# A change to a kernel

A Trainium2 kernel in raw Bass. Each change is traced through the code before it is run; then its result is given, and at the end why.

## The inputs

From the reference program:

~~~python
kernel_name = 'mk_vit_tower_postln_d2_tok_img256_r4_8ef08d'
~~~

The reference program's inputs, by name, type and shape:

~~~text
x: float32 [64, 1, 84, 84]
L0_tok_W: float32 [7, 64]
L0_tok_b: float32 [64]
L0_attn_Q: float32 [64, 64]
L0_attn_K: float32 [64, 64]
L0_attn_V: float32 [64, 64]
L0_ffn_Wr: float32 [64, 8]
L0_ffn_br: float32 [8]
L0_ffn_W1: float32 [8, 64, 64]
L0_ffn_b1: float32 [8, 64]
L0_ffn_g1: float32 [8, 64]
L0_ffn_be1: float32 [8, 64]
L0_ffn_m1: float32 [8, 64]
L0_ffn_v1: float32 [8, 64]
L0_ffn_W2: float32 [8, 64, 64]
L0_ffn_b2: float32 [8, 64]
L0_ffn_g2: float32 [8, 64]
L0_ffn_be2: float32 [8, 64]
L0_ffn_m2: float32 [8, 64]
L0_ffn_v2: float32 [8, 64]
L0_ffn_Wo: float32 [8, 64, 64]
L0_ffn_bo: float32 [8, 64]
L1_attn_E: float32 [64, 256]
L1_attn_Dx: float32 [256, 64]
L1_attn_Dy: float32 [256, 64]
L1_ffn_W_gat: float32 [64, 16]
L1_ffn_att_src: float32 [4, 4]
L1_ffn_att_dst: float32 [4, 4]
L1_ffn_b_gat: float32 [16]
L1_ffn_ln_gamma: float32 [16]
L1_ffn_ln_beta: float32 [16]
L1_ffn_W1: float32 [4, 64, 128]
L1_ffn_b1: float32 [4, 128]
L1_ffn_W2: float32 [4, 128, 64]
L1_ffn_b2: float32 [4, 64]
L1_ffn_edge_index: int32 [2, 262144]
~~~

## The kernel

This version passes the check below. Parts that the changes do not touch are left out, as marked.

~~~python
from contextlib import ExitStack
import numpy as np
import concourse.bass as bass
from concourse import mybir
ALU = mybir.AluOpType
ACT = mybir.ActivationFunctionType
F32 = mybir.dt.float32
BF16 = mybir.dt.bfloat16
I32 = mybir.dt.int32
AX_X = mybir.AxisListType.X
B, IMG = 64, 84
T, D = 64, 64
NTOK = B * T
P = 128
# ... lines 15 to 33 left out
RUN = 2
# ... lines 35 to 38 left out
SORTED = 256
SHIFT = SORTED.bit_length() - 1
RB = SORTED // 16
EARLY_SORT = 14
ALWAYS = 10
ASKED = ((10,), (11, 12), (13, 14, 15))
SENT = 16 * ALWAYS
# ... lines 46 to 81 left out
def shape_constants():
# ... lines 83 to 96 left out
    return {
# ... lines 98 to 103 left out
        "c_later": np.triu(np.ones((P, P), np.float32), 1),
# ... lines 105 to 111 left out
    def then(self, ins):
        self.mark(ins)
        self.wait()
# ... lines 115 to 120 left out
    def mark(self, ins):
        ins.then_inc(self.sem, 1)
        self.n += 1
        return self.n
# ... lines 125 to 128 left out
    st = ExitStack()
    st.sb = lambda name, shape, dt=F32: st.enter_context(nc.sbuf_tensor(name, shape, dt))
    st.sem = lambda name: new_semaphore(nc, G, name)
    return st
def new_semaphore(nc, G, name):
    G.semaphores.append(nc.alloc_semaphore(name=name))
# ... lines 135 to 139 left out
    G.semaphores = []
LG = 4
LC = NC // LG
class LayerNorm:
# ... lines 144 to 154 left out
    def vector(self, dve):
        self.add_squares(dve)
        self.sum_ready_for_act(dve)
        self.scale(dve)
# ... lines 159 to 168 left out
    def scale(self, dve):
# ... lines 170 to 181 left out
    def root(self, act, eps):
        act.wait_ge(self.sum_ready, 1)
        act.activation(self.std[:, :], self.sum[:, :], ACT.Sqrt, bias=eps, scale=1.0 / D).then_inc(self.std_ready, 1)
# ... lines 185 to 187 left out
def centre(dve, own, x, total, shape):
    own.then(dve.tensor_reduce(total, x, AX_X, ALU.add))
    own.then(dve.scalar_tensor_tensor(out=x, in0=total.unsqueeze(len(shape) - 1).to_broadcast(shape), scalar=-1.0 / D,
# ... lines 191 to 195 left out
class ToFeatures:
    def __init__(self, st, name, src, dst, ready, bank0=0):
# ... lines 198 to 203 left out
    def tensor(self, pe, G):
        for g in range(NG):
            pe.wait_ge(self.ready, g + 1)
            for i in range(CPT):
                c = g * GC + 2 * i
                ins = pe.transpose(self.bank(G, g)[:, i * P:(i + 1) * P],
                                   self.src[:, c:c + 2, :].rearrange("p c d -> p (c d)"), G.ident[:, :])
# ... lines 211 to 224 left out
def tokens_and_counts(nc, G, A):
    with stage(nc, G) as st:
# ... lines 227 to 236 left out
        W = SPREAD // 2
        hot = [st.sb(f"dst_one_hot{u}", [P, W // RUN, P, RUN], BF16) for u in range(2)]
        spare = hot[1][:, :, :, :].rearrange("p b v i -> p (b v i)")
# ... lines 240 to 242 left out
        zero = st.sb("zero_weights", [P, P], BF16)
# ... lines 244 to 275 left out
        with nc.Block() as block:
            @block.sync
            def _(sp):
# ... lines 279 to 285 left out
                sp.dma_start(G.ident[:, :], A["c_ident"]).then_inc(c_in, 16)
            @block.scalar
            def _(act):
# ... lines 289 to 309 left out
                def signs_of(q):
# ... lines 311 to 313 left out
                    for k in range(SIGNS):
                        ins = act.activation(hot[q % 2][:, :, 64 + HOTS + k, :], x, ACT.Sign, bias=edge[:, k:k + 1])
# ... lines 316 to 337 left out
            def _(pe):
# ... lines 339 to 352 left out
                def embed(j):
                    if j == 7:
                        pe.wait_ge(h_act, 1)
                    for v in range(NOP):
                        y = Y[:, v, :, :].rearrange("w (r u b) i -> w u r (b i)", u=2, b=2)
                        for u in range(2):
                            ins = pe.matmul(G.bank[1 + j % 7][rows_of(u), 0:NTOK // 16], Wj[:, j * NOP + v, :],
                                            y[:, u, :, :], start=(v == 0), stop=(v == NOP - 1),
                                            skip_group_check=True)
                    ins.then_inc(h_mm, 1)
                def count(u):
                    for e in range(0, W, PAIR):
                        b, i = e // RUN, e % RUN
                        ins = pe.matmul(G.bank[0][:, 0:P], hot[u][:, b, 0:64, i:i + PAIR],
                                        hot[u][:, b, 64:P, i:i + PAIR], start=False, stop=True,
                                        skip_group_check=True)
# ... lines 369 to 372 left out
                pe.matmul(G.bank[0][:, 0:P], zero[:, :], zero[:, :], start=True, stop=True)
                pe.wait_ge(hot_s, 1)
                pe.wait_ge(signs_s, 1)
                count(0)
                for j in range(4, 8):
                    embed(j)
                for q in range(1, NS):
                    pe.wait_ge(hot_s, q + 1)
                    pe.wait_ge(signs_s, q + 1)
                    count(q % 2)
# ... lines 383 to 389 left out
            def _(dve):
                o = Steps(dve, own)
                dve.memset(zero[:, :], 0.0).then_inc(zero_s, 1)
# ... lines 393 to 422 left out
                def one_hots(q):
                    for half_of, at, values in ((hi, 0, 64), (lo, 64, HOTS)):
                        x = half_of[:, q * W:(q + 1) * W].rearrange("p (b i) -> p b i", i=RUN)
                        for v in range(values):
                            ins = dve.tensor_scalar(hot[q % 2][:, :, at + v, :], x, float(v), None, ALU.is_equal)
# ... lines 428 to 476 left out
def scatter_last_batch(G, A, pool, scat, rounds):
    m, n = rounds_to_scatter(G, pool)
    for j in rounds:
        with pool.If(m - n * RB > j - RB):
            scatter_round(G, A, pool, j, scat)
def wait_for_scatter(G, pool, scat, rounds):
    m, n = rounds_to_scatter(G, pool)
    for j in rounds:
        with pool.If(m - n * RB > j - RB):
            if j == rounds[-1]:
                pool.wait_ge(scat, 256 * len(rounds))
            else:
                with pool.If(m - n * RB < j + 2 - RB):
                    pool.wait_ge(scat, 256 * (j - rounds[0] + 1))
class Experts0Weights:
    def __init__(self, st):
# ... lines 493 to 503 left out
        self.scale = st.sb("e0_a2_diagonal", [P, NPAIR, P])
        self.bias = st.sb("e0_b2_by_expert", [P, NPAIR, EXP0])
        self.ones = st.sb("e0_ones", [P, P])
# ... lines 507 to 533 left out
    def constants(self, dve):
        dve.memset(self.eps[:, :], BN_EPS).then_inc(self.var_s, 1)
        o = self.steps = Steps(dve, self.own)
        o.mark(dve.memset(self.ones[:, :], 1.0))
        o.mark(dve.memset(self.bias[:, :, :], 0.0))
        dve.wait_ge(self.loaded, 192)
        centre(dve, o, self.Wo[:, :, :, :].rearrange("p u q d -> p (u q) d"),
               self.Wo_sum[:, :, :].rearrange("p u q -> p (u q)"), [P, 2 * NPAIR, D])
        centre(dve, o, self.bo[:, :].unsqueeze(1), self.bo_sum[:, :], [EXP0, 1, D])
    def fold(self, dve, ident):
        o = self.steps
        dve.wait_ge(self.std_s, 2)
        for i in "12":
            x = {n: self.par[n + i][:, :] if i == "1" else self.par[n + i][:, :, :].rearrange("p u q -> p (u q)")
                 for n in ("b", "g", "be", "m", "A", "B", "t")}
            o.then(dve.reciprocal(x["A"], x["t"]))
            o.then(dve.tensor_tensor(x["A"], x["A"], x["g"], ALU.mult))
            o.then(dve.tensor_tensor(x["B"], x["b"], x["m"], ALU.subtract))
            o.then(dve.tensor_tensor(x["B"], x["B"], x["A"], ALU.mult))
            o.then(dve.tensor_tensor(x["B"], x["B"], x["be"], ALU.add))
        o.mark(dve.tensor_scalar(self.par["low2"][:, :, :], self.par["B2"][:, :, :], -1.0, None, ALU.mult))
        for q in range(NPAIR):
            o.mark(dve.tensor_scalar(self.scale[:, q, :], ident[:, :], self.par["A2"][:, 0, q:q + 1], None, ALU.mult))
            for e in range(2):
                o.mark(dve.tensor_copy(self.bias[rows_of(e), q, 2 * q + e:2 * q + e + 1],
                                       self.par["B2"][rows_of(e), 0, q:q + 1]))
        o.wait()
def attention0_sort_and_experts0(nc, G, A):
    w = G.e0
    with stage(nc, G) as st:
        Qw = st.sb("q_w", [D, D])
        Kw = st.sb("k_w", [D, D])
        IV = st.sb("ident_v", [P, 2 * D])
        IVs = st.sb("ident_v_sum", [P, 2])
        iv_s = st.sem("ident_v_centred")
        GT = st.sb("g_t", [P, D])
        Z = st.sb("z_then_h1", [P, NTOK // 2])
        SE = st.sb("scores_and_probs_t_then_h2w", [P, 2 * NC * P])
        S = SE[:, 0:NC * P].rearrange("p (c t) -> p c t", t=P)
        ET = SE[:, NC * P:2 * NC * P].rearrange("p (c t) -> p c t", t=P)
        HVP = st.sb("h_and_v_then_places", [P, NC * 2 * D])
        HV = HVP[:, :].rearrange("p (c f) -> p c f", f=2 * D)
        other = st.sb("other_image", [P, P])
        nmax = st.sb("neg_max", [P, NC])
        rmax = st.sb("row_max", [P, NC])
        rsum = st.sb("row_sum", [P, NC])
        rinv = st.sb("row_inv", [P, NC])
        R = st.sb("rows_sum", [P, NC, D])
        par_in = st.sem("attn0_params_in")
        g_mm = st.sem("g_mm")
        g_kept = st.sem("g_kept")
        z_mm, z_act, hv_mm, hv_act = st.sem("z_mm"), st.sem("z_kept"), st.sem("hv_mm"), st.sem("hv_kept")
        s_mm, s_max, s_neg, s_exp = st.sem("scores_mm"), st.sem("scores_max"), st.sem("scores_neg"), st.sem("probs")
        t_mm, t_act = st.sem("probs_turned"), st.sem("probs_t_kept")
        ao_mm = st.sem("attn_out_mm")
        own_a = st.sem("attn0_dve_steps")
        half_of_s = SE[:, 0:NC * D].rearrange("p (c d) -> p c d", d=D)
        ln0 = LayerNorm(st, "ln0", R, G.tm, half_of_s)
        tf0 = ToFeatures(st, "ln0_turn", G.tm, G.hT, ln0.normed)
        iota = G.iota[:, 0:P]
        later = st.sb("later", [P, P], BF16)
# ... lines 595 to 601 stand in the diff
        full_i = st.sb("bin_raw_i", [P, SORTED], I32)
        bin_i = st.sb("bin_i", [P, SORTED], I32)
        hi_i = st.sb("key_high_i", [P, SORTED], I32)
        lo_i = st.sb("key_low_i", [P, SORTED], I32)
        pad = st.sb("pad_f", [P, SORTED])
        pad_i = st.sb("pad_i", [P, SORTED], I32)
        bin_f = st.sb("bin_f", [P, SORTED])
        bin_b = st.sb("bin_twice_bf16", [P, SORTED, 2], BF16)
        cont = st.sb("same_bin_as_before", [P, SORTED])
        pos = st.sb("place_in_run", [P, SORTED])
        rank = st.sb("rank_f", [P, SORTED])
        hi_f, lo_f = st.sb("key_high_f", [P, SORTED]), st.sb("key_low_f", [P, SORTED])
        rank_i = st.sb("rank_i", [P, SORTED], I32)
        hot = G.hot
        tmax = st.sb("bin_max", [P, 1])
        tmx = st.sb("bin_max_all", [P, 1])
        p_i = st.sb("parts_i", [P, 1], I32)
        r_f = st.sb("rounds_f", [P, 1])
        r_g = st.sb("groups_f", [P, 1])
        asked = st.sb("asked_f", [P, NCH])
        over = st.sb("more_than_sent", [P, 2])
        iota_s, c_in, none_s, none_in = st.sem("iota_s"), st.sem("later_in"), st.sem("empty_ready"), st.sem("emptied")
        tri_s, own0, own, hot_s = (st.sem("triangles"), st.sem("sort_dve_setup"), st.sem("sort_dve_steps"),
                                   st.sem("bin_one_hots"))
        rank_mm, read_s, sum_mm = st.sem("rank_mm"), st.sem("ranks_read"), st.sem("totals_mm")
        idx_s, scat, free = st.sem("slot_index_ready"), st.sem("slots_written"), st.sem("slot_buffers_free")
        asked_s = st.sem("scatter_rounds_ready")
        cnt_s, cmax_s, seen = st.sem("bin_counted"), st.sem("bin_max_ready"), st.sem("slot_index_seen")
        seen_dve, scat_last = st.sem("sort_dve_seen"), st.sem("slots_written_last")
        PER = 512
        cand, both = G.keys[:, 0:CAND], G.keys[:, :]
        feat = st.sb("e0_feat", [P, 2, T])
        gate = st.sb("e0_gate", [P, EXP0])
        gm = st.sb("e0_gate_max", [P, 1])
        gs = st.sb("e0_gate_sum", [P, 1])
        gi = st.sb("e0_gate_inv", [P, 1])
        gT = st.sb("e0_gate_t", [EXP0, P])
        bo2 = st.sb("e0_bo_and_b2", [EXP0, D])
        H1 = Z[:, :].rearrange("p (a u t) -> p a u t", a=2, u=2)
        H2w = SE[:, :].rearrange("p (a u q t) -> p a u q t", a=2, u=2, q=NPAIR)
        place = HVP[:, 0:6 * TILE].bitcast(BF16).rearrange("p (a t r) -> p a t r", a=SEND_BUFS, t=SEND)
        RT = HVP[:, 6 * TILE:7 * TILE]
        wrep = HVP[:, 7 * TILE:8 * TILE].rearrange("p (u q f) -> p u q f", u=2, q=NPAIR)
        keyed = st.sb("rank_prod_then_keyed", [P, SEND_BUFS, 2, SEND, P], BF16)
        prod = keyed[:, 0, :, :, :].rearrange("p k t b -> p (k t b)").bitcast(F32).rearrange("p (t b) -> p t b", b=P)
        later_f = keyed[:, 1, 0, 0:2, :].rearrange("p t b -> p (t b)").bitcast(F32)
        bias_kept = st.sb("e0_bias", [P, D])
        sent_low = st.sb("sent_low", [P, SENT_RANKS])
        mean_sq = st.sb("mean_square_of_ln1", [P, NC])
        own_e = st.sem("e0_dve_steps")
        feat_s, log_mm, neg_s, exp_s = st.sem("e0_feat_s"), st.sem("e0_log_mm"), st.sem("e0_neg"), st.sem("e0_exp")
        gate_s, gT_mm, gT_s, rep_mm = (st.sem("e0_gate_s"), st.sem("e0_gt_mm"), st.sem("e0_gt_s"), st.sem("e0_rep_mm"))
        a2_mm, w2_s, bo_mm, bo_s, bias_mm, tm_s = (st.sem("e0_a2_rows"), st.sem("e0_w2_scaled"), st.sem("e0_bo_mm"),
                                                  st.sem("e0_bo_kept"), st.sem("e0_bias_mm"), st.sem("e0_tokens_biased"))
        l1_mm, l1_s, l2_mm, gw_s, o_mm, o_s = (st.sem("e0_l1_mm"), st.sem("e0_l1_relu"), st.sem("e0_l2_mm"),
                                               st.sem("e0_gated"), st.sem("e0_out_mm"), st.sem("e0_out_kept"))
        folded, kept_s = st.sem("e0_weights_folded"), st.sem("e0_bias_kept")
        rt_mm, rt_s = st.sem("e0_out_by_feature_mm"), st.sem("e0_out_by_feature_kept")
        made_s, sent_s = st.sem("places_made"), st.sem("places_sent")
        ln1 = LayerNorm(st, "ln1", R, G.tm, half_of_s)
        tf1 = ToFeatures(st, "ln1_turn", G.tm, G.hT, ln1.normed)
        N = NG * NPAIR
        LOOKED, MADE = ALWAYS, SENT // SEND
        out_bank = (6, 7, 2, 3)
# ... lines 666 to 672 stand in the diff
        def full_batches(eng):
            return eng.value_load(G.full_batches[0:1, 0:1], min_val=0, max_val=EW // SORTED - 1)
        with nc.Block() as block:
            @block.gpsimd
            def _(pool):
                pool.iota(G.iota[:, :], [[1, SENT_RANKS]], base=0, channel_multiplier=0,
                          allow_small_or_imprecise_dtypes=True).then_inc(iota_s, 1)
                pool.wait_ge(none_in, 16)
                early = full_batches(pool)
                with pool.If(early > 0):
                    with pool.Fori(0, early) as b:
                        pool.wait_ge(idx_s, b + 1)
                        pool.sem_inc(seen, 1)
                        for j in range(RB):
                            scatter_round(G, A, pool, j, scat)
                        pool.wait_ge(scat, b * (16 * SORTED) + 16 * SORTED)
                        pool.sem_inc(free, 1)
                pool.wait_ge(cnt_s, 1)
                pool.partition_all_reduce(tmx[:, :], tmax[:, :], P, bass.bass_isa.ReduceOp.max).then_inc(cmax_s, 1)
                pool.wait_ge(asked_s, 1)
                scatter_last_batch(G, A, pool, scat_last, range(0, RB))
                wait_for_scatter(G, pool, scat_last, range(0, RB))
            @block.sync
            def _(sp):
                sp.dma_start(Qw[:, :], A["L0_attn_Q"]).then_inc(par_in, 16)
                sp.dma_start(Kw[:, :], A["L0_attn_K"]).then_inc(par_in, 16)
                for u in range(2):
                    sp.dma_start(IV[rows_of(u), 0:D], A["c_ident"][0:D, 0:D]).then_inc(par_in, 16)
                    sp.dma_start(IV[rows_of(u), D:2 * D], A["L0_attn_VT"]).then_inc(par_in, 16)
                sp.dma_start(other[:, :], A["c_other"]).then_inc(par_in, 16)
                sp.dma_start(later_f[:, :], A["c_later"]).then_inc(c_in, 16)
                w.load(A, sp)
                sp.wait_ge(none_s, 1)
                sp.dma_start(A["slots"].rearrange("(p s) o -> p (s o)", p=P)[:, 0:PART], none[:, :]).then_inc(none_in, 16)
                sp.wait_ge(none_in, 16)
            @block.tensor
            def _(pe):
                def layer1(n):
                    g, q = n // NPAIR, n % NPAIR
                    if n >= 2:
                        pe.wait_ge(l1_s, 2 * (n - 1))
                    for u in range(2):
                        r = rows_of(u)
                        pe.matmul(G.bank[2 * (n % 2) + u][:, :], w.W1[r, q, :], G.hT[r, g * TILE:(g + 1) * TILE],
                                  start=True, stop=True).then_inc(l1_mm, 1)
                def layer2(n):
                    q = n % NPAIR
                    if n == 0:
                        pe.wait_ge(w2_s, 1)
                    else:
                        pe.wait_ge(gw_s, 2 * n)
                    for u in range(2):
                        pe.wait_ge(l1_s, 2 * n + u + 1)
                        for e in range(2):
                            ins = pe.matmul(G.bank[4 + u][rows_of(e ^ u), :], w.W2[rows_of(e), q, :],
                                            H1[rows_of(e), n % 2, u, :], start=True, stop=True, skip_group_check=True)
                        ins.then_inc(l2_mm, 1)
# ... lines 730 to 736 stand in the diff
                        for k in range(2):
                            ins = pe.matmul(sent[:, k * SENT_RANKS:(k + 1) * SENT_RANKS], keyed[:, q % SEND_BUFS, k, i, :],
                                            place[:, q % SEND_BUFS, i, :], start=False, stop=(t == SENT - 1),
                                            skip_group_check=True)
                    ins.then_inc(sent_s, 1)
                def out(g):
                    pe.wait_ge(gw_s, 2 * NPAIR * (g + 1))
                    if g >= 1:
                        pe.wait_ge(o_s, g)
                    for q in range(NPAIR):
                        for u in range(2):
                            ins = pe.matmul(G.bank[6][rows_of(u), :], w.Wo[:, u, q, :], H2w[:, g % 2, u, q, :],
                                            start=(q == 0), stop=(q == NPAIR - 1), skip_group_check=True)
                    ins.then_inc(rt_mm, 1)
                def to_tokens(g):
                    pe.wait_ge(rt_s, g + 1)
                    for i in range(CPT):
                        ins = pe.transpose(G.bank[6][:, i * P:(i + 1) * P], RT[:, i * P:(i + 1) * P], G.ident[:, :])
                    ins.then_inc(o_mm, 1)
                def add(weights, x, start=False):
                    return pe.matmul(count, weights, x, start=start, stop=True, skip_group_check=True)
                def count_round(j, b):
# ... lines 759 to 769 stand in the diff
                                    skip_group_check=True)
                ins.then_inc(g_mm, 1)
                pe.wait_ge(g_kept, 1)
                for g in range(NG):
                    for u in range(2):
                        r = rows_of(u)
                        ins = pe.matmul(G.bank[4 + g][r, :], GT[r, :], G.hT[r, g * TILE:(g + 1) * TILE],
                                        start=True, stop=True, skip_group_check=True)
                    ins.then_inc(z_mm, 1)
                for g in range(NG):
                    pe.wait_ge(z_act, NG if g >= 2 else g + 1)
                    for i in range(CPT):
                        c = slice((g * CPT + i) * P, (g * CPT + i + 1) * P)
                        for u in range(2):
                            r = rows_of(u)
                            ins = pe.matmul(G.bank[2 * g + u][:, i * P:(i + 1) * P], Z[r, c], G.hT[r, c],
                                            start=True, stop=True)
                    ins.then_inc(s_mm, 1)
                pe.wait_ge(iv_s, 2)
                for g in range(NG):
                    pe.wait_ge(s_max, (g + 1) * GC)
                    for i in range(CPT):
                        c = slice((g * CPT + i) * P, (g * CPT + i + 1) * P)
                        for u in range(2):
                            r = rows_of(u)
                            ins = pe.matmul(G.bank[2 * g + u][:, i * P:(i + 1) * P], G.hT[r, c], IV[r, :],
                                            start=True, stop=True)
                    ins.then_inc(hv_mm, 1)
                for k in range(NT):
                    pe.wait_ge(s_exp, (k + 1) * CPT)
                    if k >= 6:
                        pe.wait_ge(t_act, k - 5)
                    else:
                        pe.wait_ge(hv_act, 2 * (k // 2) + 2)
                    for i in range(CPT):
                        ins = pe.transpose(G.bank[k % 6][:, i * P:(i + 1) * P], S[:, k * CPT + i, :], G.ident[:, :])
                    ins.then_inc(t_mm, 1)
                pe.wait_ge(hv_act, NT)
                for k in range(4):
                    pe.wait_ge(t_act, 2 * k + 2)
                    for i in range(8):
                        c = 8 * k + i
                        ins = pe.matmul(G.bank[out_bank[k]][:, i * D:(i + 1) * D], ET[:, c, :], HV[:, c, D:2 * D],
                                        start=True, stop=True)
                    ins.then_inc(ao_mm, 1)
                pe.wait_ge(ln0.x_ready, 2)
                pe.wait_ge(tri_s, 2)
                pe.matmul(G.bank[7][:, 0:2 * P], zero, zeros[:, :], start=True, stop=True)
                early = full_batches(pe)
                with pe.If(early > 0):
# ... lines 820 to 831 stand in the diff
                        ins = pe.matmul(a2_rows[rows_of(e), q * D:(q + 1) * D], w.ones[rows_of(e), 0:D],
                                        w.scale[rows_of(e), q, rows_of(e)], start=True, stop=True, skip_group_check=True)
                ins.then_inc(a2_mm, 1)
                for q in range(NPAIR):
                    pe.matmul(bo_b2, w.bias[:, q, :], w.Wo[:, 0, q, :], start=(q == 0), stop=False)
                pe.matmul(bo_b2, G.ident[0:EXP0, 0:EXP0], w.bo[:, :], start=False, stop=True).then_inc(bo_mm, 1)
                tf0.tensor(pe, G)
                tf0.wait_group(pe, 0)
                tf0.wait_group(pe, 1)
                layer1(0)
                tf0.wait(pe)
                layer1(1)
                pe.wait_ge(feat_s, 1)
                pe.matmul(logits, feat[:, :, :].rearrange("d r f -> d (r f)"), w.Wr[:, :], start=True, stop=False)
                pe.matmul(logits, w.ones[0:1, :], w.br[:, :], start=False, stop=True).then_inc(log_mm, 1)
                pe.wait_ge(gate_s, 1)
                pe.wait_ge(bo_s, 1)
                pe.transpose(gates_t, gate[:, :], G.ident[:, :]).then_inc(gT_mm, 1)
                pe.wait_ge(w2_s, 1)
                pe.wait_ge(gT_s, 1)
                for u in range(2):
                    for q in range(NPAIR):
                        ins = pe.matmul(gate_rows[:, (u * NPAIR + q) * T:(u * NPAIR + q + 1) * T], w.pick[:, u, q, :],
                                        gT[:, 0:T], start=True, stop=True)
                ins.then_inc(rep_mm, 1)
                pe.matmul(bias, gT[:, :], bo2[:, :], start=True, stop=True).then_inc(bias_mm, 1)
                m, n = batch_rounds(G, pe)
                for j in range(ALWAYS):
                    count_round(j, early)
                for js in ASKED:
# ... lines 862 to 873 stand in the diff
                        layer1(n)
                    if n >= 1:
                        layer2(n - 1)
                    if n >= 5 and n % NPAIR == 1:
                        out(n // NPAIR - 1)
                    if n >= 5 and n % NPAIR == 2:
                        to_tokens(n // NPAIR - 1)
                    if n >= LOOKED + 4:
                        send(n - LOOKED - 4)
                out(NG - 1)
                send(N - LOOKED - 3)
                to_tokens(NG - 1)
                for q in range(N - LOOKED - 2, MADE):
                    send(q)
                tf1.tensor(pe, G)
            @block.scalar
            def _(act):
                def relu1(n):
                    for u in range(2):
                        act.wait_ge(l1_mm, 2 * n + u + 1)
                        if n >= 2:
                            act.wait_ge(l2_mm, 2 * (n - 1))
                        q = n % NPAIR
                        act.activation(H1[:, n % 2, u, :], G.bank[2 * (n % 2) + u][:, :], ACT.Relu,
                                       bias=w.par["B1"][:, q:q + 1], scale=w.par["A1"][:, q:q + 1]).then_inc(l1_s, 1)
                def keep_out(g):
                    act.wait_ge(rt_mm, g + 1)
                    act.copy(RT[:, :], G.bank[6][:, :]).then_inc(rt_s, 1)
                act.wait_ge(g_mm, 1)
                act.copy(GT[:, :], G.bank[0][:, 0:D]).then_inc(g_kept, 1)
                for g in range(NG):
                    act.wait_ge(z_mm, g + 1)
                    act.copy(Z[:, g * TILE:(g + 1) * TILE], G.bank[4 + g][:, :]).then_inc(z_act, 1)
                for g in range(NG):
                    act.wait_ge(hv_mm, g + 1)
                    for u in range(2):
                        act.copy(HV[:, chunks_of(g, u), :],
                                 G.bank[2 * g + u][:, :].rearrange("p (c f) -> p c f", f=P)).then_inc(hv_act, 1)
                    act.wait_ge(s_neg, g + 1)
                    for c in range(g * GC, (g + 1) * GC):
                        act.activation(S[:, c, :], S[:, c, :], ACT.Exp, bias=nmax[:, c:c + 1],
                                       accum_out=rsum[:, c:c + 1]).then_inc(s_exp, 1)
                for k in range(NT):
                    act.wait_ge(t_mm, k + 1)
                    act.copy(ET[:, k * CPT:(k + 1) * CPT, :], G.bank[k % 6][:, :]).then_inc(t_act, 1)
                w.roots(act)
                ln0.scalar(act, G.ln_eps[:, 0:1])
                tf0.scalar(act, G)
                relu1(0)
                relu1(1)
                act.wait_ge(neg_s, 1)
                act.activation(gate[:, :], logits, ACT.Exp, bias=gm[:, 0:1], accum_out=gs[:, 0:1]).then_inc(exp_s, 1)
                for n in range(2, N):
                    relu1(n)
                    if n >= 5 and n % NPAIR == 1:
# ... lines 929 to 933 left out
            def _(dve):
                dve.memset(none[:, :], -1.0).then_inc(none_s, 1)
                dve.memset(ones[:, :], 1.0)
                dve.memset(zeros[:, :], 0.0).then_inc(tri_s, 1)
# ... lines 938 to 940 left out
                dve.tensor_scalar(upto[:, :], later_f[:, :], -1.0, 1.0, ALU.mult, ALU.add).then_inc(tri_s, 1)
# ... lines 942 to 946 left out
                early = full_batches(dve)
# ... lines 948 to 952 left out
                def rounds_of(o, b, work):
                    for j in range(ALWAYS):
                        work(j)
                    asked_rounds(o, b, work)
                def asked_rounds(o, b, work):
                    o.wait()
                    dve.sem_inc(seen_dve, 1)
                    for js in ASKED:
                        at, j = o.n, js[0]
                        with dve.If(m - b * RB > j):
                            for i in js:
# ... lines 964 to 966 left out
                        with dve.If(m - b * RB < j + 1):
                            dve.wait_ge(o.sem, o.base + at)
                            dve.sem_inc(o.sem, o.n - at)
                def sort_batch(o, b):
# ... lines 971 to 981 left out
                    for is_wide, keys in ((0, cand), (1, both)):
                        at = o.n
                        with dve.If(wide > 0) if is_wide else dve.If(wide < 1):
                            rounds_of(o, b, sort_round(keys))
                        with dve.If(wide < 1) if is_wide else dve.If(wide > 0):
# ... lines 987 to 996 left out
                    dve.sem_inc(seen_dve, 1)
                def one_hots(o, j):
                    c = slice(16 * j, 16 * j + 16)
                    o.then(dve.tensor_tensor(
                        hot[:, c, :].rearrange("p t (b i) -> p t b i", i=2),
                        iota.rearrange("p (b i) -> p b i", i=2).unsqueeze(1).to_broadcast([P, 16, P // 2, 2]),
                        bin_b[:, c, :].unsqueeze(2).to_broadcast([P, 16, P // 2, 2]), ALU.is_equal))
                    dve.sem_inc(hot_s, 1)
                def asked_one_hots(o, b):
                    dve.sem_inc(seen_dve, 1)
                    for js in ASKED:
                        here = o.n
                        with dve.If(m - b * RB > js[0]):
                            for j in js:
                                one_hots(o, j)
                            dve.sem_inc(seen_dve, 1)
                        with dve.If(m - b * RB < js[0] + 1):
                            dve.wait_ge(own, o.base + here)
                            dve.sem_inc(own, len(js))
                            dve.sem_inc(hot_s, len(js))
                    o.wait()
                def parts_of_keys(o):
                    o.mark(dve.tensor_copy(pad_i[:, :], pad[:, :]))
                    o.mark(dve.tensor_scalar(bin_i[:, :], full_i[:, :], P - 1, BIN_BITS, ALU.bitwise_and,
                                             ALU.logical_shift_left))
                    o.mark(dve.tensor_scalar(hi_i[:, :], k_i[:, :], KEY_SET - 1, KEY_LOW, ALU.bitwise_and,
                                             ALU.logical_shift_right))
                    o.mark(dve.tensor_scalar(lo_i[:, :], k_i[:, :], (1 << KEY_LOW) - 1, None, ALU.bitwise_and))
                    o.mark(dve.tensor_tensor(cont[:, 1:SORTED], bin_f[:, 1:SORTED], bin_f[:, 0:SORTED - 1],
                                             ALU.is_equal))
                    o.then(dve.tensor_scalar(k_i[:, :], k_i[:, :], KEY_SET - 1, KEY_SET, ALU.bitwise_and,
                                             ALU.bitwise_or))
                    o.mark(dve.tensor_copy(hi_f[:, :], hi_i[:, :]))
                    o.mark(dve.tensor_copy(lo_f[:, :], lo_i[:, :]))
                    o.mark(dve.tensor_scalar(pad_i[:, :], pad_i[:, :], BIN_BITS + 8, None, ALU.logical_shift_left))
                    o.then(dve.tensor_tensor_scan(pos[:, :], cont[:, :], cont[:, :], 0.0, ALU.mult, ALU.add))
                    o.mark(dve.tensor_scalar(G.key_high[:, :, :], twice(hi_f), 1.0, None, ALU.add))
                    o.mark(dve.tensor_scalar(G.key_low[:, :, :], twice(lo_f), -float(1 << KEY_LOW - 1), None, ALU.add))
                    o.then(dve.tensor_tensor(bin_i[:, :], bin_i[:, :], pad_i[:, :], ALU.bitwise_or))
                def ranks_counted(o, b):
                    o.then(dve.tensor_copy(G.slot_key[:, :], k_i[:, :]))
                    dve.wait_ge(rank_mm, b + 1)
                    dve.sem_inc(seen_dve, 1)
                def look_up(o, j):
                    o.wait()
                    for t in range(16):
                        c = 16 * j + t
                        o.mark(dve.tensor_tensor_reduce(out=prod[:, t, :], in0=count, in1=hot[:, c, :], scale=1.0,
                                                        scalar=0.0, op0=ALU.mult, op1=ALU.add,
                                                        accum_out=rank[:, c:c + 1]))
                def ranks(o):
                    o.wait()
                    dve.sem_inc(read_s, 1)
                    o.then(dve.tensor_tensor(rank[:, :], rank[:, :], pos[:, :], ALU.add))
                    o.mark(dve.tensor_copy(G.rank[:, :, :], twice(rank)))
                    o.then(dve.tensor_copy(rank_i[:, :], rank[:, :]))
# ... lines 1053 to 1063 stand in the diff
                    f.then(dve.tensor_scalar(tmax[:, :], tmx[:, :], float(PART), 1.0, ALU.min, ALU.max))
                    f.mark(dve.tensor_scalar(over[:, 0:1], r_f[:, :], float(ALWAYS), None, ALU.is_gt))
                    f.mark(dve.tensor_scalar(over[:, 1:2], tmx[:, :], float(SENT_RANKS), None, ALU.is_gt))
                    f.then(dve.tensor_scalar(tmax[:, :], tmax[:, :], 15.0, None, ALU.add))
                    f.then(dve.tensor_copy(p_i[:, :], tmax[:, :]))
                    f.then(dve.tensor_scalar(G.groups[:, :], p_i[:, :], 4, None, ALU.logical_shift_right))
                    f.then(dve.tensor_copy(r_g[:, :], G.groups[:, :]))
                    for j in range(NCH):
                        f.mark(dve.tensor_scalar(asked[:, j:j + 1], r_g[:, :], float(-(CW // 16) * j), float(CW // 16),
                                                 ALU.add, ALU.min))
                    f.wait()
                    f.then(dve.tensor_scalar(asked[:, :], asked[:, :], 256.0, 16.0, ALU.mult, ALU.max))
                    f.then(dve.tensor_copy(G.asked[:, :], asked[:, :]))
                    f.then(dve.tensor_scalar(tmx[:, :], tmx[:, :], 1.0, None, ALU.max))
                    f.then(dve.tensor_scalar(tmx[:, :], tmx[:, :], 1.0 / PART, 0.5 - 0.5 / PART, ALU.mult, ALU.add))
                    f.then(dve.tensor_copy(p_i[:, :], tmx[:, :]))
                    f.mark(dve.tensor_copy(G.passes[:, :], p_i[:, :]))
                    f.then(dve.tensor_copy(tmx[:, :], p_i[:, :]))
                    f.then(dve.tensor_scalar(tmx[:, :], tmx[:, :], 1.0, None, ALU.subtract))
                    f.then(dve.tensor_copy(G.earlier[:, :], tmx[:, :]))
                    f.then(dve.tensor_tensor(over[:, 0:1], over[:, 0:1], over[:, 1:2], ALU.max))
                    f.then(dve.tensor_tensor(r_f[:, :], r_f[:, :], over[:, 0:1], ALU.mult))
                    f.then(dve.tensor_copy(G.scatter_rounds[:, :], r_f[:, :]))
                    dve.sem_inc(asked_s, 1)
                def make(q):
                    if q >= SEND_BUFS:
                        dve.wait_ge(sent_s, q - SEND_BUFS + 1)
                    c, r = slice(q * SEND, (q + 1) * SEND), q % SEND_BUFS
                    def twos(x, n):
                        return x[:, c, :].unsqueeze(2).to_broadcast([P, SEND, n // 2, 2])
                    dve.tensor_tensor(place[:, r, :, :].rearrange("p t (b i) -> p t b i", i=2),
                                      G.iota[:, :].rearrange("p (b i) -> p b i", i=2).unsqueeze(1)
                                      .to_broadcast([P, SEND, SENT_RANKS // 2, 2]), twos(G.rank, SENT_RANKS), ALU.is_equal)
                    for k, key in enumerate((G.key_high, G.key_low)):
                        ins = dve.tensor_tensor(keyed[:, r, k, :, :].rearrange("p t (b i) -> p t b i", i=2),
                                                G.hot[:, c, :].rearrange("p t (b i) -> p t b i", i=2), twos(key, P),
                                                ALU.mult)
                    ins.then_inc(made_s, 1)
                def gated(n, u):
                    g, q = n // NPAIR, n % NPAIR
                    dve.wait_ge(l2_mm, 2 * n + u + 1)
                    dve.scalar_tensor_tensor(
                        out=H2w[:, g % 2, u, q, :].rearrange("p (b f) -> p b f", f=T),
                        in0=G.bank[4 + u][:, :].rearrange("p (b f) -> p b f", f=T), scalar=w.par["low2"][:, u, q:q + 1],
                        in1=wrep[:, u, q, :].unsqueeze(1).to_broadcast([P, TILE // T, T]), op0=ALU.max, op1=ALU.mult
                        ).then_inc(gw_s, 1)
                def residual(g):
                    dve.wait_ge(o_mm, g + 1)
                    c = slice(g * GC, (g + 1) * GC)
                    dve.tensor_tensor(R[:, c, :], G.bank[6][:, :].rearrange("p (c d) -> p c d", d=D),
                                      G.tm[:, c, :], ALU.add).then_inc(o_s, 1)
                    dve.wait_ge(o_s, g + 1)
                    dve.sem_inc(ln1.x_ready, 1)
                for g in range(NG):
                    dve.wait_ge(s_mm, g + 1)
                    for i in range(GC):
                        c = g * GC + i
                        ins = dve.tensor_tensor_reduce(out=S[:, c, :],
                                                       in0=G.bank[2 * g + i % 2][:, i // 2 * P:(i // 2 + 1) * P],
                                                       in1=other[:, :], scale=1.0, scalar=-3e38, op0=ALU.add,
                                                       op1=ALU.max, accum_out=rmax[:, c:c + 1])
# ... lines 1125 to 1130 left out
                w.fold(dve, G.ident)
# ... lines 1132 to 1140 left out
                with dve.If(early > 0):
                    with dve.Fori(0, early) as b:
                        o = Steps(dve, own, b * PER)
                        bins(o)
                        for j in range(RB):
# ... lines 1146 to 1149 left out
                        for j in range(RB):
# ... lines 1151 to 1153 left out
                        dve.wait_ge(sum_mm, b + 1)
                        dve.wait_ge(free, b + 1)
                        o.close(PER)
                o = Steps(dve, own, early * PER)
# ... lines 1158 to 1162 left out
                ln0.scale(dve)
# ... lines 1164 to 1191 left out
                for j in range(8, ALWAYS):
                    one_hots(o, j)
                asked_one_hots(o, early)
                parts_of_keys(o)
                ranks_counted(o, early)
                f = Steps(dve, cnt_s, 0)
                for n_e in range(N):
# ... lines 1199 to 1205 left out
                    if n_e == LOOKED:
                        asked_rounds(o, early, lambda j: look_up(o, j))
# ... lines 1208 to 1231 left out
                e.then(dve.tensor_copy(sent_low[:, :], sent[:, SENT_RANKS:2 * SENT_RANKS]))
                e.then(dve.scalar_tensor_tensor(out=G.raw[:, 0:SENT_RANKS], in0=sent[:, 0:SENT_RANKS],
# ... lines 1234 to 1243 left out
def sort_list(G, dve, o, rounds, seen=None):
# ... lines 1245 to 1259 left out
def attention1(nc, G, A):
    with stage(nc, G) as st:
# ... lines 1262 to 1267 left out
        CH = [NC, P]
# ... lines 1269 to 1274 left out
        total = st.sb("step_total", CH)
# ... lines 1276 to 1282 left out
        u_mm, u_s, sum_mm = st.sem("u_mm"), st.sem("u_relu"), st.sem("sum_mm")
# ... lines 1284 to 1290 left out
        G.table_out = st.sem("table_out")
# ... lines 1292 to 1305 left out
        with nc.Block() as block:
# ... lines 1307 to 1326 left out
            def _(pe):
# ... lines 1328 to 1347 left out
                sums(NG - 1).then_inc(sum_mm, 1)
                pe.wait_ge(rate_s, 1)
                def spread(k):
                    for i in range(CPT):
                        c = k * CPT + i
                        ins = pe.matmul(G.bank[2 * (k % 2) + i // 2][:, (i % 2) * 2 * P:(i % 2 + 1) * 2 * P],
                                        G.ident[0:NC, c:c + 1].to_broadcast([NC, P]),
# ... lines 1355 to 1425 left out
            def _(dve):
# ... lines 1427 to 1450 left out
                dve.wait_ge(sum_mm, 1)
# ... lines 1452 to 1462 left out
                o.mark(dve.tensor_copy(by_image(total, 0, 1), by_image(u, 0, 1)))
                o.mark(dve.tensor_tensor(by_image(total, 1, T), by_image(grown, 0, T - 1), by_image(u, 1, T),
                                         ALU.add))
                o.wait()
                o.then(dve.tensor_scalar(total[:, :], total[:, :], L1_EPS, None, ALU.max))
                o.then(dve.reciprocal(rates[:, 0, :], total[:, :]))
# ... lines 1469 to 1522 left out
                lnw.scale(dve)
# ... lines 1524 to 1533 left out
def graph_fill(nc, G, A):
    with stage(nc, G) as st:
# ... lines 1536 to 1546 left out
        with nc.Block() as block:
            @block.gpsimd
            def _(pool):
# ... lines 1550 to 1552 left out
                with pool.If(n > 1):
# ... lines 1554 to 1563 left out
            def _(dve):
# ... lines 1565 to 1572 left out
                with dve.If(n > 1):
                    with dve.Fori(0, (n - 1) * per) as i:
                        r = Steps(dve, own, i * PER + start)
                        r.then(dve.tensor_scalar(full[:, :], slot[:, :], G.n_bin[:, 0:1], None, ALU.is_lt))
# ... lines 1577 to 1585 left out
def graph_and_experts(nc, G, A):
    with stage(nc, G) as st:
        sb, sem = st.sb, st.sem
# ... lines 1589 to 1630 left out
        before = sb("expert_before", [P, 16])
# ... lines 1632 to 1668 left out
        with nc.Block() as block:
            @block.sync
            def _(sp):
# ... lines 1672 to 1683 left out
                with sp.Fori(0, n) as k:
                    with sp.If(k > 0):
# ... lines 1686 to 1699 left out
            def _(pool):
# ... lines 1701 to 1706 left out
                with pool.Fori(0, n) as k:
                    pool.wait_ge(list_ready, k + 1)
                    pool.sem_inc(seen, 1)
                    for g in range(fold):
                        with pool.If(m + k * fold > g):
# ... lines 1712 to 1715 left out
                        if g % per_chunk == 0 and g > 0:
                            with pool.If(m + k * fold < g + 1):
# ... lines 1718 to 1759 left out
            def _(act):
# ... lines 1761 to 1775 left out
                def gate(g):
# ... lines 1777 to 1780 left out
                    act.activation(s3[:, c], s2[:, c], ACT.Sqrt, bias=G.ln_eps[:, 0:1], scale=1.0 / 16).then_inc(std_b, 1)
# ... lines 1782 to 1786 left out
                def root(g):
                    act.wait_ge(sum_s, g + 1)
                    act.activation(ln_std[:, half(g)], ln_sum[:, half(g)], ACT.Sqrt, bias=G.ln_eps[:, 0:1], scale=1.0 / D
# ... lines 1790 to 1793 left out
                with act.If(last > 0):
# ... lines 1795 to 1903 left out
            def rows_of_chunk(dve, f, k, j, count):
# ... lines 1905 to 1907 left out
                dve.wait_ge(gat[j], k * (16 * CW) + count)
# ... lines 1909 to 1991 left out
            def _(dve):
# ... lines 1993 to 2012 left out
                with dve.If(last > 0):
# ... lines 2014 to 2052 left out
def program(nc, A):
# ... lines 2054 to 2056 left out
    G = Shared()
    with stage(nc, G) as st:
        G.bank = [st.enter_context(nc.psum_tensor(f"bank{i}", [P, TILE], F32)) for i in range(8)]
        G.hT = st.sb("h_features", [P, NTOK // 2])
        G.ident = st.sb("ident", [P, P])
        G.ln_eps = st.sb("ln_eps", [P, 1])
        G.rounds = st.sb("sort_rounds", [P, 1], I32)
        G.wide = st.sb("keys_are_left", [P, 1], I32)
        G.batches = st.sb("sort_batches", [P, 1], I32)
        G.full_batches = st.sb("sort_batches_but_last", [P, 1], I32)
        G.slot_key = st.sb("slot_key", [P, SORTED])
        G.slot_idx = st.sb("slot_index", [P, SORTED], I32)
        G.scatter_rounds = st.sb("scatter_rounds", [P, 1], I32)
        G.passes = st.sb("graph_passes", [P, 1], I32)
        G.asked = st.sb("rows_asked", [P, NCH], I32)
        G.earlier = st.sb("graph_passes_but_last", [P, 1], I32)
        G.groups = st.sb("first_groups", [P, 1], I32)
        G.n_bin = st.sb("n_bin", [P, 1])
        G.n_far = st.sb("n_far", [P, NC])
        G.mean_sq = st.sb("mean_square_of_tokens", [P, NC])
        G.keys = st.sb("edge_keys_then_tokens", [P, CAND + EW])
        G.tm = G.keys[:, 0:NC * D].rearrange("p (c d) -> p c d", d=D)
        tokens_and_counts(nc, G, A)
        G.raw = st.sb("list_raw", [P, PART])
        G.sorted = st.sb("list_sorted", [P, PART])
        G.key_i = st.sb("list_key_i", [P, PART], I32)
        G.place_i = st.sb("list_place_i", [P, PART], I32)
        G.src_i = st.sb("list_src_i", [P, PART], I32)
        with stage(nc, G) as early:
            G.iota = early.sb("ranks_iota", [P, SENT_RANKS], BF16)
            G.rank, G.key_high, G.key_low = (early.sb(n + "_twice", [P, SORTED, 2], BF16)
                                             for n in ("rank", "key_high", "key_low"))
            G.hot = early.sb("bin_one_hot", [P, SORTED, P], BF16)
            G.e0 = Experts0Weights(early)
            attention0_sort_and_experts0(nc, G, A)
        fresh_semaphores(nc, G)
        G.gathered = st.sb("gathered", [P, PART, ROW])
        G.tab = st.sb("node_rows_own", [P, NC, ROW])
        attention1(nc, G, A)
        graph_fill(nc, G, A)
        G.far = st.sb("far_row", [P, ROW])
        G.xo = st.sb("expert_out", [P, NC, EXP1 * D])
# ... lines 2099 to 2131 left out
~~~

## The check

Each version is built for the chip and then run in the instruction-level simulator with its race detector on. The run must end, and the outputs must be finite and agree with the reference within bounds. A version can fail by a data race, a semaphore race, a deadlock, NaN or inf, wrong values, a read of memory that it has not written, or a refusal by the build. The simulator fills memory that was never written with NaN and refuses most reads of bytes that still belong to an earlier tile.

## Change 1, to the kernel above

~~~diff
--- before.py
+++ after.py
@@ -595,7 +595,7 @@
         upto = st.sb("upto", [P, P], BF16)
         zeros = st.sb("zeros_bf", [P, 2 * P], BF16)
         zero = zeros[:, 0:P]
-        ones = st.sb("ones_bf", [P, P], BF16)
+        ones = st.sb("ones_bf", [P, 1], BF16)
         none = st.sb("empty_slots", [P, PART])
         sk = st.sb("sorted_keys", [P, SORTED])
         k_i = st.sb("key_i", [P, SORTED], I32)
@@ -666,7 +666,7 @@
         a2_rows, logits, bias = G.bank[5][:, 0:NPAIR * D], G.bank[4][:, 0:EXP0], G.bank[5][:, 256:256 + D]
         gates_t, bo_b2, gate_rows = G.bank[4][0:EXP0, P:2 * P], G.bank[6][0:EXP0, 0:D], G.bank[6][:, :]
         sent = G.bank[7][:, 0:2 * SENT_RANKS]
-        count, total = G.bank[7][:, 0:P], G.bank[7][:, P:2 * P]
+        count, total = G.bank[7][:, 0:P], G.bank[7][:, P:P + 1]
         assert 2 * SENT_RANKS == 3 * P and SENT_RANKS == PART
         def twice(x):
             return x[:, :].unsqueeze(2).to_broadcast([P, SORTED, 2])
@@ -730,7 +730,7 @@
                 def send(q):
                     pe.wait_ge(made_s, q + 1)
                     if q == 0:
-                        pe.matmul(sent, zero[:, :], G.hot[:, 0:3, :].rearrange("p t b -> p (t b)"), start=True, stop=False,
+                        pe.matmul(sent, zero, G.hot[:, 0:3, :].rearrange("p t b -> p (t b)"), start=True, stop=False,
                                   skip_group_check=True)
                     for i in range(SEND):
                         t = q * SEND + i
@@ -759,11 +759,7 @@
                     pe.wait_ge(hot_s, b * RB + (j + 1))
                     for t in range(16 * j, 16 * j + 16):
                         add(later[:, :], hot[:, t, :])
-                def total_rounds(js):
-                    for t in range(16 * js[0], 16 * js[-1] + 16):
-                        pe.matmul(total, ones[:, :], hot[:, t, :], start=False, stop=True, skip_group_check=True)
-                def nothing_more():
-                    return pe.matmul(total, zero[:, :], zero[:, :], start=False, stop=True, skip_group_check=True)
+                        pe.matmul(total, hot[:, t, :], ones[:, 0:1], start=False, stop=True, skip_group_check=True)
                 pe.wait_ge(par_in, 112)
                 for u in range(2):
                     ins = pe.matmul(G.bank[0][rows_of(u), 0:D], Qw[:, :], Kw[:, :], start=True, stop=True,
@@ -820,12 +816,11 @@
                     with pe.Fori(0, early) as b:
                         for j in range(RB):
                             count_round(j, b)
-                        add(zero[:, :], zero[:, :]).then_inc(rank_mm, 1)
-                        total_rounds(range(RB))
+                        add(zero, zero).then_inc(rank_mm, 1)
                         pe.wait_ge(read_s, b + 1)
                         for t in range(SORTED):
                             add(upto[:, :], hot[:, t, :])
-                        nothing_more().then_inc(sum_mm, 1)
+                        add(zero, zero).then_inc(sum_mm, 1)
                 pe.wait_ge(folded, 1)
                 for q in range(NPAIR):
                     for e in range(2):
@@ -862,12 +857,7 @@
                     with pe.If(m - early * RB > js[0]):
                         for j in js:
                             count_round(j, early)
-                add(zero[:, :], zero[:, :]).then_inc(rank_mm, 1)
-                total_rounds(range(ALWAYS))
-                for js in ASKED:
-                    with pe.If(m - early * RB > js[0]):
-                        total_rounds(js)
-                nothing_more().then_inc(sum_mm, 1)
+                add(zero, zero).then_inc(rank_mm, 1)
                 pe.wait_ge(kept_s, 1)
                 for n in range(N + 1):
                     if 2 <= n < N:
@@ -1053,11 +1043,8 @@
                     o.then(dve.tensor_tensor(G.slot_idx[:, :], rank_i[:, :], bin_i[:, :], ALU.bitwise_or))
                     dve.sem_inc(idx_s, 1)
                 def largest_bin(f):
-                    dve.wait_ge(sum_mm, n)
-                    dve.tensor_tensor_reduce(out=prod[:, 0, :], in0=total, in1=G.ident[:, :], scale=1.0, scalar=0.0,
-                                             op0=ALU.mult, op1=ALU.add, accum_out=G.n_bin[:, 0:1]).then_inc(tri_s, 1)
-                    dve.wait_ge(tri_s, 3)
-                    f.then(dve.tensor_copy(tmax[:, :], G.n_bin[:, :]))
+                    f.then(dve.tensor_copy(tmax[:, :], total))
+                    f.mark(dve.tensor_copy(G.n_bin[:, :], total))
                 def sizes(f):
                     dve.wait_ge(cmax_s, 1)
                     f.mark(dve.tensor_copy(r_f[:, :], G.rounds[:, :]))
~~~

### Trace

1. The diff, hunk by hunk.
 a. `ones` shrinks from [P, P] to [P, 1] BF16 in SBUF.
 b. `total` shrinks from bank 7 columns 128..255 to column 128 alone.
 c. `send(0)` passes `zero` in place of `zero[:, :]`.
 d. `count_round` gains a matmul per t into `total`, with `hot[:, t, :]` stationary and `ones[:, 0:1]` moving. `total_rounds` and `nothing_more` go.
 e. The early loop drops `total_rounds`, and `sum_mm` now rides on `add(zero, zero)`.
 f. The last batch drops its total rounds and its `sum_mm` increment.
 g. `largest_bin` drops the waits on `sum_mm` and `tri_s`, and copies `total` to `tmax` and to `G.n_bin`.

2. Hunks a and d, shapes. Is the new product the same number? The Trainium skill (TensorE: Matmul & The Clock Gate) states that a matmul computes `lhsT.T @ rhs`. With lhsT = `hot[:, t, :]` [128 keys, 128 bins] and rhs = ones [128, 1], the output is [128, 1], where row b is the number of partitions whose one-hot at t names bin b. Before, `ones.T @ hot` gave the bin counts along columns in every row, and the product with `G.ident` picked entry (b, b). Both give the count of bin b on partition b. Both operands are bf16, the output is F32 in PSUM, and one column lies within bank 7. These operands are legal in form.

3. Accumulation state. Column 128 must start at zero with a defined bit. `pe.matmul(G.bank[7][:, 0:2 * P], zero, zeros[:, :], start=True, stop=True)` writes columns 0..255 on all 128 partitions, so column 128 is included. It holds 0 and its bit is set. Each later matmul has start=False, so it adds. The interleaved `add(later...)` touches columns 0..127, also start=False, so no clear falls between. For j = 0: t = 0..15, sixteen adds into `count` and sixteen into `total`. For j = 9: t = 144..159. The last asked round, j = 15, has t = 240..255. Sums stay small integers, exact in fp32.

4. Who writes `ones` before the first read? `dve.memset(ones[:, :], 1.0)` has no increment, then the memset of `zeros` raises `tri_s`, and `upto` raises it again. The PE waits `tri_s` at 2 before the zeroing matmul, hence before any `count_round`. The PSUM page of the Trainium skill makes the VectorE queue strict FIFO, and its VectorE page says the next op starts only after the pipe empties. The bytes are therefore written before the increment that the PE sees.

5. Could a 2-byte row misplace the F32 tensor `none` declared after it? An F32 operand must start at a multiple of 4. Placement is the allocator's, and no printed line fixes an address from the size of `ones`; nothing printed shows a misaligned start.

6. Early loop, `early` = 1, b = 0. RB = 16 rounds run, each waiting `hot_s` at j + 1 = 1..16, each adding to both columns. `add(zero, zero)` raises `rank_mm` to 1. DVE reads the counts, `read_s` reaches 1, and then 256 `upto` adds reach columns 0..127 only. `add(zero, zero)` raises `sum_mm` to 1, and DVE's `wait_ge(sum_mm, b + 1)` is met. MATMULs complete in order, so that increment covers the reads of `hot` by both kinds of matmul before DVE moves to the next batch. `total` has gained the early keys once. With `early` = 0 neither side enters.

7. Last batch. Ten unconditional rounds, then each group of `ASKED` under `pe.If(m - early * RB > js[0])`, now carry the total adds in the same taken branches as before. A skipped group adds nothing, as with the old guarded `total_rounds(js)`. The counts agree.

8. Is the read of `total` still ordered without `sum_mm`? The removed wait was `dve.wait_ge(sum_mm, n)`. The program order on DVE is `ranks_counted(o, early)`, then `f = Steps(dve, cnt_s, 0)`, then the loop over `n_e`. `largest_bin(f)` takes that f; its call lies among left-out lines, yet it cannot precede f's creation there. `ranks_counted` does `dve.wait_ge(rank_mm, b + 1)` with b = `early`. The PE raises `rank_mm` to early + 1 on the matmul issued after every total add. In-order MATMUL completion makes column 128 final at that point. The missing wait is covered by `rank_mm`.

9. Does the shorter wait open a bank conflict? After `rank_mm`, the old code still wrote `total` in bank 7; the new one does not. The PE next writes bank 7 in `send(0)`, behind `made_s` at 1, at n = 14. `layer1` uses banks 0..3, `layer2` 4 and 5, `out` and `to_tokens` bank 6. DVE's reads of `total` are ordered against `send(0)` if `largest_bin` precedes `make(0)`, whose call is left out. The diff does not move either call, and the old reduction read the same bank at the same point. The reads fall after `rank_mm` with no writer of bank 7 active.

10. Steps of f. `f.then(tensor_copy(tmax, total))` raises `cnt_s` to 1 and waits for it. `f.mark(tensor_copy(G.n_bin, total))` raises it to 2. The Pool's `wait_ge(cnt_s, 1)` can be met only from the first on, since the second is issued after the wait for the first. So could `partition_all_reduce` see `tmax` half written? No: value 1 is the completion of that copy. The second increment can land before the Pool looks, which a greater-or-equal wait tolerates; both come from DVE in order. `sizes` continues f from 2 after `cmax_s`, and each `then` counts on from there. The rewrite of `tmax` in `sizes` follows `wait_ge(cmax_s, 1)`.

11. `G.n_bin`. Its printed use is `G.n_bin[:, 0:1]` in `graph_fill`, a later block; the mark is counted in f, and `f.then` in `sizes` waits past it. Shape [P, 1] matches both copies, and a VectorE read of PSUM with one PSUM input is legal.

12. Removed increments. `tri_s` now ends at 2; the printed waits ask 2. `sum_mm` ends at `early`; the remaining printed wait in this stage asks b + 1 ≤ `early`. The removed scratch write to `prod[:, 0, :]` only frees that buffer. `zero` is already the AP `zeros[:, 0:P]`, and the zeroing matmul passes it bare, so hunk c denotes the same bytes. No wait is starved.

13. Weighing. No fault follows from the printed lines. The riskiest access is DVE's read of `total` without `sum_mm`, closed by `dve.wait_ge(rank_mm, b + 1)` together with the total adds preceding that increment. Residual doubt lies in the left-out call sites and the 2-byte allocation. The forecast is that the version passes.

Verdict before the run: it passes the check (chance of passing: 88 in 100).

### Result

The version passed the check. It also gave the right result on a Trainium2 chip.

## Why change 1 passed

A near version failed with a data race:

~~~text
RaceCondition: Single-core race (core 0)
READ(bin_max) without proper synchronization with prior op WRITE(bin_max) which is DVE instruction #1495, but this READ is only synchronized with DVE instructions through #1494.
Prior Instruction I-9363 : DVE TensorCopy out=[dt.float32@bin_max_set:[[1, 128], [1, 1]]] in=[dt.float32@bank7_set+128:[[512, 128], [1, 1]]]  update:S[bin_counted]++1
Current Instruction I-3329 :  PL PartitionAllReduce wait:S[bin_counted]>=1 out=[dt.float32@bin_max_all_set:[[1, 128], [1, 1]]] in=[dt.float32@bin_max_set:[[1, 128], [1, 1]]] isa_opcode=240 verify=True op_name=PartitionAllReduce _channels=128 _reduce_op=ReduceOp.max  update:S[bin_max_ready]++1
~~~

From that version to this one:

~~~diff
--- before.py
+++ after.py
@@ -1044,6 +1044,6 @@
                     dve.sem_inc(idx_s, 1)
                 def largest_bin(f):
+                    f.then(dve.tensor_copy(tmax[:, :], total))
                     f.mark(dve.tensor_copy(G.n_bin[:, :], total))
-                    f.then(dve.tensor_copy(tmax[:, :], total))
                 def sizes(f):
                     dve.wait_ge(cmax_s, 1)
~~~

`partition_all_reduce` on the Pool reads `tmax` (`bin_max`) behind `pool.wait_ge(cnt_s, 1)`, a wait that names no instruction, only a count. The version holds because `f.then(dve.tensor_copy(tmax[:, :], total))` comes first: `f` starts at 0, so that copy's own completion raises `cnt_s` to 1, and `then` waits for it before `f.mark(dve.tensor_copy(G.n_bin[:, :], total))` is issued and raises it to 2.

The near version has those two lines the other way round. The `n_bin` copy then gives the 1, and the `tmax` copy gives the 2. The message shows it: the write of `bin_max` is DVE instruction #1495, it updates `bin_counted`, and the Pool's read waits for `bin_counted>=1`, which covers DVE only through #1494. The deciding rule, that a wait orders a read after a write on another engine if it counts an increment by the writer or by a later compute instruction of the writer's engine, and not if it counts only an increment by an earlier one, comes from the message and the code.

The dropped `sum_mm` wait also had to be replaced. `ranks_counted` waits for `rank_mm` at `b + 1` with b = `early`, and the PE raises it on `add(zero, zero)`, after every add into `total`. The Trainium skill states that matmuls complete in program order, so `total` is final.

The trace in hindsight. Step 10 decided it, with step 8: step 10 counted `cnt_s` as 1 for the `tmax` copy and 2 for the `n_bin` copy, which is the order the near version broke. Step 4 is false where it says "the next op starts only after the pipe empties": the skill's VectorE page adds that a next op that is not held starts earlier, and that this flush is not a data-visibility fence. Its strict FIFO part stands, and the run reports no race on `ones`. Steps 8 and 9 rested on the left-out call sites of `largest_bin` and `make`, and step 5 left the placement after the 2-byte row open. The pass settles all three for this version.

To carry over. When a change drops or reorders steps that count up one semaphore, recount which instruction brings it to the value another engine waits for, and check that this instruction is the writer of what that engine reads, or is a compute instruction that comes after a compute writer on the same engine, or stands, on whatever engine, behind a wait for the writer, or is or follows an explicit drain that comes after a compute writer on the same engine.
